# A change to a kernel

A Trainium2 kernel in raw Bass. Each change is traced through the code before it is run; then its result is given, and at the end why.

## The inputs

From the reference program:

~~~python
kernel_name = 'mk_hybrid_d1_jaxref_r8_07c625'
~~~

The reference program's inputs, by name, type and shape:

~~~text
L0_attn_a_x: float32 [16, 256, 128]
L0_attn_a_wq: float32 [128, 128]
L0_attn_a_wk: float32 [128, 128]
L0_attn_a_wv: float32 [128, 128]
L0_attn_b_w_q: float32 [16, 64, 128]
L0_attn_b_w_k: float32 [16, 64, 128]
L0_attn_b_w_v: float32 [16, 64, 128]
L0_attn_b_w_o: float32 [1024, 128]
L0_ffn_W1: float32 [8, 128, 512]
L0_ffn_b1: float32 [8, 512]
L0_ffn_W2: float32 [8, 512, 128]
L0_ffn_b2: float32 [8, 128]
L0_ffn_Wr: float32 [128, 8]
L0_ffn_br: float32 [8]
~~~

## The kernel

This version passes the check below. Parts that the changes do not touch are left out, as marked.

~~~python
from contextlib import ExitStack
import numpy as np
import concourse.bass as bass
from concourse import mybir
F32 = mybir.dt.float32
F32R = mybir.dt.float32r
BF16 = mybir.dt.bfloat16
I32 = mybir.dt.int32
ALU = mybir.AluOpType
ACT = mybir.ActivationFunctionType
AX = mybir.AxisListType
P = 128
NB, M, D = 16, 256, 128
TPB = M // P
NT = NB * TPB
H, DK = 16, 64
NPAIR = H // 2
E, F = 8, 512
FC = F // P
GROUPS = 2
GB = NB // GROUPS
GT = GB * TPB
NJ = GT + E - 1
NL = GROUPS * NJ
W1W = F + FC
W2W = FC * D + D
RING = 4
EPS = 1e-5
SCALE_A = float(1.0 / np.sqrt(np.float32(D)))
SCALE_B = float(1.0 / np.sqrt(np.float32(DK)))
MASKED, HIGHEST = -3.0e38, 3.4e38
YCHUNKS = ((0, 6), (6, 12), (12, 18), (18, NJ))
XCHUNKS = ((0, 4), (4, NJ))
C_ID, C_UP, C_ONE = 0, P, 2 * P
C_ZERO, C_MASK = 3 * P, 4 * P
C_E8 = 5 * P
C_SCAN = C_E8 + E
C_TILE = C_SCAN + E * GT
C_W = C_TILE + NJ * E
def one_pass(ap):
    return ap.bitcast(F32R)
def ds(i, n=1):
    return bass.ds(i, n)
def fixed(v):
    return isinstance(v, int)
def wait(eng, sem, value):
    if not fixed(value) or value > 0:
        eng.wait_ge(sem, value)
def turns(eng, body, first, last, n=2):
    assert first % n == 0 and last % n == 0
    with eng.Fori(first // n, last // n) as turn:
        for u in range(n):
            body(turn * n + u, u)
def peeled(body, first, last, n=2):
    for s in range(first, last):
        body(s, s % n)
def head_at(h):
    return h ^ 1
V_TURNS = {0: (0, 0), 2: (1, 0), 4: (0, 1), 9: (1, 1)}
def expert_steps(eng, step):
    second = NJ // RING * RING
    peeled(step, 0, 2 * RING, RING)
    turns(eng, step, 2 * RING, second, RING)
    peeled(step, second, second + RING, RING)
    turns(eng, step, second + RING, NL // RING * RING, RING)
    peeled(step, NL // RING * RING, NL + 5, RING)
def has(b, n=NB):
    return not fixed(b) or 0 <= b < n
def build(nc, x, wqk_a, wv_a, rope, w_q, w_k, wv_b, w_o, W1, b1t, W2, b2, Wr, br, cst, out):
    ctx = ExitStack()
    with ctx:
        def sb(name, shape, dt=F32):
            return ctx.enter_context(nc.sbuf_tensor(name, shape, dt))
        def sem(name):
            return ctx.enter_context(nc.semaphore(name))
        xs_dram = [nc.dram_tensor(f"xs_dram{g}", [P * NJ, D], F32, kind="Internal").ap() for g in range(GROUPS)]
        ys_dram = [nc.dram_tensor(f"ys_dram{g}", [P * NJ, D], F32, kind="Internal").ap() for g in range(GROUPS)]
        X = sb("X", [P, NT, D])
        CST = sb("CST", [P, C_W])
        ident = CST[:, C_ID:C_ID + P]
        upperb = sb("upperb", [P, P], BF16)
        onesb = sb("onesb", [P, P], BF16)
        half = sb("half", [P, TPB])
        WQK = sb("WQK", [P, 4, D])
        WVA = sb("WVA", [P, D])
        ROPE = sb("ROPE", [P, 2, 2 * M])
        QKh, QKl = (sb(n, [P, H, D]) for n in ("QKh", "QKl"))
        WVBh, WVBl = (sb(n, [P, H * DK]) for n in ("WVBh", "WVBl"))
        WO = sb("WO", [P, NPAIR, D])
        W1S = sb("W1S", [P, E, W1W])
        W2S = sb("W2S", [P, E, W2W])
        WRS = sb("WRS", [P, E])
        BRS = sb("BRS", [P, E])
        LN = {}
        for n in "AFB":
            LN[n] = {
                "stats": sb(f"stats{n}", [P, 2, TPB, 6]), "mv": sb(f"mv{n}", [P, 2, TPB, 2]),
                "var": sb(f"var{n}", [P, 2, TPB]), "rstd": sb(f"rstd{n}", [P, 2, TPB]),
                "out": LN["A"]["out"] if n == "B" else sb(f"ln{n}", [P, 2, TPB, D]),
                "s_stats": sem(f"ln{n}_stats"), "s_mv": sem(f"ln{n}_mv"), "s_var": sem(f"ln{n}_var"),
                "s_rstd": sem(f"ln{n}_rstd"), "s_out": sem(f"ln{n}_out"),
            }
        TOK = sb("TOK", [P, NT, D])
        XY = sb("XY", [P, NL, D])
        lent = XY[:, NJ:NL, :].rearrange("p j d -> p (j d)")
        xs1 = sb("xs1", [P, 2, D])
        w1b1 = sb("w1b1", [P, 2, W1W])
        xnT = sb("xnT", [P, 2, M])
        rot = w1b1[:, :, 0:2 * M]
        qks = lent[:, 4 * TPB * M:4 * TPB * M + 2 * M]
# ... lines 111 to 114 left out
        pTa = lent[:, 2 * TPB * M:4 * TPB * M].rearrange("p (a b m) -> p a b m", a=2, b=TPB)
        xh, xl = (sb(n, [P, 2, M]) for n in ("xh", "xl"))
        g0 = lent[:, 2 * H * DK:2 * H * DK + 2 * P].rearrange("p (a q) -> p a q", a=2)
        gh, gl = (sb(n, [P, 2, P]) for n in ("gh", "gl"))
# ... lines 119 to 121 left out
        pT1 = lent[:, 2 * H * DK + 2 * P:2 * H * DK + 4 * P].rearrange("p (a q) -> p a q", a=2)
        vh, vl = (sb(n, [P, 2, H * DK]) for n in ("vh", "vl"))
        v1 = lent[:, 0:2 * H * DK].rearrange("p (a c) -> p a c", a=2)
        yT = sb("yT", [P, 2, NPAIR, M])
        WQB = yT[0:DK, 0, :, :].rearrange("p a (c d) -> p (a c) d", c=2)
        WKB = yT[0:DK, 1, :, :].rearrange("p a (c d) -> p (a c) d", c=2)
        WVB = pb.rearrange("p a b -> p (a b)")[:, 0:H * DK]
# ... lines 129 to 132 left out
        LG = sb("LG", [P, NT, E])
        GATE = sb("GATE", [P, NT])
        POS = sb("POS", [P, NT], I32)
        TE = sb("TE", [P, NL], I32)
# ... lines 137 to 158 left out
        PS = ctx.enter_context(nc.psum_tensor("PS", [P, 8, 512], F32))
# ... lines 160 to 167 left out
        r_xT_ps, r_xT, r_tok, r_lg_ps, r_lg = (sem("r_" + n) for n in ("xT_ps", "xT", "tok", "lg_ps", "lg"))
# ... lines 169 to 177 left out
        b_comb, b_xT_ps, b_xT, b_xl, b_v_ps, b_v, b_vl, b_out_ps, b_x = (
            sem("b_" + n) for n in ("comb", "xT_ps", "xT", "xl", "v_ps", "v", "vl", "out_ps", "x"))
        b_g_ps, b_g, b_gl, b_s_ps, b_nb, b_exp, b_rinv, b_p, b_pT_ps, b_pTh, b_pT, b_av, b_y = (
            sem("b_h" + n) for n in ("g_ps", "g", "gl", "s_ps", "nb", "exp", "rinv", "p", "pT_ps", "pTh", "pT", "av", "y"))
        dve_waited, pool_waited = sem("dve_waited"), sem("pool_waited")
        x_done, s_out = sem("x_done"), sem("out_stored")
        block = ctx.enter_context(nc.Block())
        @block.sync
        def _(sp):
# ... lines 187 to 226 left out
            for q in range(8):
                sp.wait_ge(x_done, q + 1)
                sp.dma_start(ov[:, 4 * q:4 * q + 4, :], X[:, 4 * q:4 * q + 4, :]).then_inc(s_out, 16)
            sp.wait_ge(s_out, 8 * 16)
        @block.gpsimd
        def _(pool):
            nc.gpsimd.memset(XY[:, 0:NJ, :], 0.0).then_inc(s_zero, 1)
            pool.wait_ge(s_castb, 1)
            def rstd(ln, n, slot):
                pool.wait_ge(ln["s_var"], n + 1)
                nc.gpsimd.tensor_tensor(ln["rstd"][:, slot, :], ln["var"][:, slot, :], half[:, :],
                                        ALU.pow).then_inc(ln["s_rstd"], 1)
            def scatter(k, t):
                tile = GT * (k % GROUPS) + t
                nc.gpsimd.indirect_dma_start(
                    out=xs_dram[k % GROUPS], out_offset=bass.IndirectOffsetOnAxis(ap=POS[:, tile:tile + 1], axis=0),
                    in_=TOK[:, tile, :], in_offset=None).then_inc(scattered[k], 16)
            def before_scatters(k):
                pool.wait_ge(r_step, STEPS * (k + 1))
                pool.wait_ge(r_tok, GB * (k + 1))
                if k < GROUPS:
                    pool.wait_ge(s_xs0, 32)
                else:
                    for c in range(len(XCHUNKS)):
                        pool.wait_ge(xs_in[k - GROUPS][c], 16)
            def gather(k, t):
                tile = GT * (k % GROUPS) + t
                nc.gpsimd.indirect_dma_start(
                    out=TOK[:, tile, :], out_offset=None, in_=ys_dram[k % GROUPS],
                    in_offset=bass.IndirectOffsetOnAxis(ap=POS[:, tile:tile + 1], axis=0)
                ).then_inc(gathered[k] if k < 3 else last_gathered[t // 4], 16)
            def attn_a(s, u):
                if has(s):
                    rstd(LN["A"], s, u)
                if has(s - 4):
                    rstd(LN["F"], s - 4, u)
                b = s - 1
                if has(b):
                    pool.wait_ge(a_qks, b + 1)
                    wait(pool, a_rope, b)
                    if fixed(b) and b == 0:
                        pool.wait_ge(s_wa, 48)
                    nc.gpsimd.tensor_tensor(rot[:, 1, :], qks[:, :], ROPE[:, 1, :], ALU.mult).then_inc(a_sin, 1)
            peeled(attn_a, 0, 8)
            turns(pool, attn_a, 8, 14)
            for s in range(14, NB + 5):
                attn_a(s, s % 2)
                if s == 14:
# ... lines 275 to 283 left out
            def attn_b(s, u, more=None):
                hb, fb = s - 1, s - 2
                for h in range(H):
                    b, hh = (hb, h - 2) if h >= 2 else (fb, h - 2 + H)
                    if has(b):
                        pool.wait_ge(b_rinv, b * H + (hh + 1))
                        pool.sem_inc(pool_waited)
                        nc.gpsimd.tensor_scalar(pb[:, hh % 4, 0:P], pb[:, hh % 4, 0:P], rib[:, hh % 4, 0:1], 1.0,
                                                ALU.mult, ALU.mult)
                        nc.gpsimd.tensor_scalar(pb[:, hh % 4, P:3 * P], pb[:, hh % 4, P:3 * P], rib[:, hh % 4, 1:2],
                                                1.0, ALU.mult, ALU.mult).then_inc(b_p, 1)
                    if h == 11 and has(fb):
                        rstd(LN["F"], fb + NB, u)
                    if h == 6 and has(s):
                        rstd(LN["B"], s, u)
                    if more is not None:
                        more(h)
            def gather1(h):
                if h == 0:
                    pool.wait_ge(ys_out[1], 16 * len(YCHUNKS))
                gather(1, h)
            def scatter2(h):
                if h == 0:
                    before_scatters(2)
                scatter(2, h)
# ... lines 309 to 324 left out
        def _(act):
            def router_copies(n, tile, slot, bank):
                act.wait_ge(LN["F"]["s_out"], n + 1)
                nc.scalar.copy(TOK[:, ds(tile, TPB), :], LN["F"]["out"][:, slot, :, :]).then_inc(r_tok, 1)
                act.wait_ge(r_xT_ps, n + 1)
                wait(act, r_lg_ps, n - 1)
                nc.scalar.copy(fT[:, slot, :], PS[:, bank, 0:M]).then_inc(r_xT, 1)
            def attn_a(s, u):
                v = (u + 1) % 2
                b = s - 1
                if has(b):
                    act.wait_ge(a_xT_ps, b + 1)
                    wait(act, a_v_ps, b - 1)
                    nc.scalar.copy(xnT[:, v, :], PS[:, 4, 0:M]).then_inc(a_xT, 1)
                b = s - 5
                if has(b):
                    router_copies(b, TPB * b, v, 7)
                b = s - 3
                if has(b):
                    act.wait_ge(a_pT_ps, b + 1)
                    wait(act, a_out_ps, b - 1)
                    nc.scalar.copy(pTa[:, v, :, :], PS[:, 3, :].rearrange("p (t m) -> p t m", t=TPB)).then_inc(a_pT, 1)
                b = s - 1
                if has(b):
                    act.wait_ge(a_qk_ps, b + 1)
                    wait(act, a_sin, b)
                    nc.scalar.copy(qks[:, :], PS[:, 1, :]).then_inc(a_qks, 1)
                b = s - 2
                if has(b):
# ... lines 354 to 362 left out
                if has(b):
                    act.wait_ge(a_v_ps, b + 1)
                    wait(act, a_out_ps, b - 1)
                    nc.scalar.copy(va[:, v, :, :], PS[:, 5, 0:TPB * D].rearrange("p (t d) -> p t d", t=TPB)).then_inc(a_v, 1)
            def route(k):
                act.wait_ge(r_step, STEPS * k + SHIFT_STEP)
                nc.scalar.activation(r_ex[:, :, :], r_sh[:, :, :], ACT.Exp).then_inc(r_exp, 1)
            def experts(layer):
                n0 = NL * layer
                def ring(j):
                    return n0 if fixed(j) and j < 2 else n0 + (j - 1)
                def step(s, u):
                    w, v = u % 2, (u + 1) % 2
                    j = s - 2
                    if has(j, NL):
                        act.wait_ge(f_xT_ps, n0 + (j + 1))
                        wait(act, f_h_ps, ring(j))
                        nc.scalar.copy(xsT[:, w, :], PS[:, 2 + w, 0:P]).then_inc(f_xT, 1)
                    j = s - 3
                    if has(j, NL):
# ... lines 383 to 389 left out
            def attn_b(s, u):
                hb, fb, v = s - 1, s - 2, (u + 1) % 2
                for h in range(H):
                    if h % 2 == 0:
                        b, hh = (hb, h - 5) if h >= 5 else (fb, h - 5 + H)
                        if has(b):
                            pair = hh // 2
                            act.wait_ge(b_av, b * H + (hh + 1))
                            if pair == 0:
                                wait(act, b_out_ps, b - 1)
                            nc.scalar.copy(yT[:, v if b is hb else u, pair, :],
                                                  PS[:, 7, 0:M]).then_inc(b_y, 1)
                    if has(hb):
                        cnt = hb * H + h
                        act.wait_ge(b_g_ps, cnt + 1)
                        wait(act, b_s_ps, cnt - 1)
                        nc.scalar.copy(one_pass(gh[:, h % 2, :]), PS[:, 4 + h % 2, P:M])
                        nc.scalar.copy(g0[:, h % 2, :], PS[:, 4 + h % 2, 0:P]).then_inc(b_g, 1)
                        if h in V_TURNS:
                            i, c = V_TURNS[h]
                            act.wait_ge(b_v_ps, hb * 4 + (2 * c + i + 1))
                            if h == 0:
                                wait(act, b_av, (hb - 1) * H)
                            to = (one_pass(vh[:, v, :]), v1[:, v, :])[i]
                            nc.scalar.copy(to[:, c * 512:c * 512 + 512], PS[:, 6, :]).then_inc(b_v, 1)
                    b, hh = (hb, h - 3) if h >= 3 else (fb, h - 3 + H)
                    if has(b):
                        cnt = b * H + hh
                        act.wait_ge(b_pT_ps, cnt + 1)
                        wait(act, b_av, cnt - 1)
                        nc.scalar.copy(one_pass(pTh[:, hh % 2, :]), PS[:, 2 + hh % 2, 0:M]).then_inc(b_pTh, 1)
                    b, hh = (hb, h - 1) if h >= 1 else (fb, H - 1)
                    if has(b):
                        cnt = b * H + hh
                        act.wait_ge(b_nb, cnt + 1)
                        wait(act, b_pT_ps, cnt - 3)
                        wait(act, b_rinv, cnt - 3)
                        r = hh % 4
                        nc.scalar.activation(pb[:, r, 0:P], PS[:, hh % 2, 0:P], ACT.Exp, bias=nbb[:, r, 0:1],
                                             scale=-1.0, accum_out=rsb[:, r, 0:1])
                        nc.scalar.activation(pb[:, r, P:3 * P], PS[:, hh % 2, P:3 * P], ACT.Exp, bias=nbb[:, r, 1:2],
                                             scale=-1.0, accum_out=rsb[:, r, 1:2]).then_inc(b_exp, 1)
                    if h == 11 and has(s):
                        act.wait_ge(b_xT_ps, s + 1)
                        wait(act, b_s_ps, (s - 1) * H)
                        nc.scalar.copy(one_pass(xh[:, u, :]), PS[:, 6, 0:M])
                        nc.scalar.copy(xnT[:, u, :], PS[:, 6, 0:M]).then_inc(b_xT, 1)
                    if h == 13 and has(fb):
                        router_copies(fb + NB, TPB * fb, u, 6)
            peeled(attn_a, 0, 8)
            turns(act, attn_a, 8, 14)
            route(0)
            turns(act, attn_a, 14, 16)
            peeled(attn_a, 16, NB + 5)
            route(1)
            for q in range(4):
                act.wait_ge(b_qk_ps, q + 1)
                nc.scalar.copy(one_pass(QKh[:, 4 * q:4 * q + 4, :]),
                               PS[:, q, :].rearrange("p (h d) -> p h d", h=4)).then_inc(b_qk, 1)
            act.wait_ge(s_wb, 64)
            nc.scalar.copy(one_pass(WVBh[:, :]), WVB).then_inc(b_wv, 1)
            experts(0)
            peeled(attn_b, 0, 1)
# ... lines 453 to 461 left out
        def _(dve):
# ... lines 463 to 466 left out
            def bn_stats(ln, n, tile, slot):
                dve.sem_inc(dve_waited)
                for i in range(TPB):
                    last = nc.vector.bn_stats(ln["stats"][:, slot, i, :], X[:, ds(tile + i), :])
                last.then_inc(ln["s_stats"], 1)
            def bn_aggr(ln, n, slot):
                dve.wait_ge(ln["s_stats"], n + 1)
                dve.sem_inc(dve_waited)
                for i in range(TPB):
                    last = nc.vector.bn_aggr(ln["mv"][:, slot, i, :], ln["stats"][:, slot, i, :])
                last.then_inc(ln["s_mv"], 1)
            def norm_var(ln, n, slot):
                dve.wait_ge(ln["s_mv"], n + 1)
                nc.vector.tensor_scalar(ln["var"][:, slot, :], ln["mv"][:, slot, :, 1], EPS, None,
                                        ALU.add).then_inc(ln["s_var"], 1)
            def norm_stats(ln, n, tile, slot):
                bn_stats(ln, n, tile, slot)
                bn_aggr(ln, n, slot)
                norm_var(ln, n, slot)
            def norm_apply(ln, n, tile, slot):
                dve.wait_ge(ln["s_rstd"], n + 1)
                for i in range(TPB):
                    last = nc.vector.tensor_scalar(ln["out"][:, slot, i, :], X[:, ds(tile + i), :],
                                                   ln["mv"][:, slot, i, 0:1], ln["rstd"][:, slot, i:i + 1],
                                                   ALU.subtract, ALU.mult)
                last.then_inc(ln["s_out"], 1)
            def logits(n, tile, bank):
                dve.wait_ge(r_lg_ps, n + 1)
                nc.vector.tensor_tensor(LG[:, ds(tile, TPB), :],
                                        PS[:, bank, M:M + TPB * E].rearrange("p (t e) -> p t e", t=TPB),
                                        BRS[:, None, :].to_broadcast([P, TPB, E]), ALU.add).then_inc(r_lg, 1)
            def attn_a(s, u):
                v = (u + 1) % 2
# ... lines 500 to 512 left out
                if has(s):
                    if not fixed(s) or s >= 2:
                        dve.wait_ge(a_xT_ps, s - 1)
                    norm_stats(LN["A"], s, TPB * s, u)
                if has(b):
                    dve.wait_ge(a_x, b + 1)
                    wait(dve, r_tok, b - 1)
                    norm_stats(LN["F"], b, TPB * b, u)
                b = s - 3
                if has(b):
# ... lines 523 to 556 left out
            def route(k):
# ... lines 558 to 561 left out
                def then(ins):
                    done[0] += 1
                    ins.then_inc(r_step, 1)
                    dve.wait_ge(r_step, done[0])
                def over_e(ap):
                    return ap.unsqueeze(2).to_broadcast([P, GT, E])
                dve.wait_ge(r_lg, GB * (k + 1))
                then(nc.vector.reduce_max(r_mx[:, :], lg, AX.X))
                then(nc.vector.tensor_tensor(r_sh[:, :, :], lg, over_e(r_mx[:, :]), ALU.subtract))
# ... lines 571 to 615 left out
            def experts(layer):
                n0 = NL * layer
                def ring(j):
                    return n0 if fixed(j) and j < 2 else n0 + (j - 1)
                def step(s, u):
                    v, w, r = (u + 1) % 2, u % 2, u % RING
# ... lines 622 to 630 left out
                    if has(j, NL):
# ... lines 632 to 638 left out
                        nc.vector.tensor_copy(w1b1[:, w, :], W1S[:, ds(e), :])
                        wait(dve, f_y, n0 if fixed(j) and j < RING else n0 + (j - (RING - 1)))
                        nc.vector.tensor_copy(w2b2[:, (u - 2) % RING, :], W2S[:, ds(e), :]).then_inc(f_w, 1)
                    j = s
                    if has(j, NL):
                        for kk in range(GROUPS):
                            for c, (j0, _) in enumerate(XCHUNKS):
                                if fixed(j) and j == (kk * NJ if kk else j0):
                                    dve.wait_ge(xs_in[GROUPS * layer + kk][c], 16)
                        wait(dve, f_xT_ps, ring(j))
                        nc.vector.tensor_copy(xs1[:, w, :], XY[:, ds(j), :]).then_inc(f_in, 1)
                expert_steps(dve, step)
            def combine(tile, s_inc):
                for i in range(TPB):
                    last = nc.vector.scalar_tensor_tensor(
                        out=X[:, ds(tile + i), :], in0=TOK[:, ds(tile + i), :], scalar=GATE[:, ds(tile + i)],
                        in1=X[:, ds(tile + i), :], op0=ALU.mult, op1=ALU.add)
                if s_inc is not None:
                    last.then_inc(s_inc, 1)
            def attn_b(s, u):
                hb, fb, v = s - 1, s - 2, (u + 1) % 2
                for h in range(H):
                    b, hh = (hb, h - 2) if h >= 2 else (fb, h - 2 + H)
                    if has(b):
                        cnt = b * H + hh
                        dve.wait_ge(b_exp, cnt + 1)
                        wait(dve, b_p, cnt - 3)
                        nc.vector.reciprocal(rib[:, hh % 4, :], rsb[:, hh % 4, :]).then_inc(b_rinv, 1)
                    b, hh = (hb, h - 1) if h >= 1 else (fb, H - 1)
                    if has(b):
                        cnt = b * H + hh
                        dve.wait_ge(b_s_ps, cnt + 1)
                        dve.sem_inc(dve_waited)
                        for c0, c1, m in ((0, P, C_MASK), (P, 3 * P, C_ZERO)):
                            ps = PS[:, hh % 2, c0:c1]
                            last = nc.vector.tensor_tensor_reduce(
                                ps, ps, CST[:, m:m + c1 - c0], -SCALE_B, HIGHEST, ALU.add, ALU.min,
                                nbb[:, hh % 4, c0 // P:c0 // P + 1])
                        last.then_inc(b_nb, 1)
                    if has(hb):
                        dve.wait_ge(b_g, hb * H + (h + 1))
                        nc.vector.tensor_tensor(one_pass(gl[:, h % 2, :]), PS[:, 4 + h % 2, P:M], gh[:, h % 2, :],
                                                ALU.subtract).then_inc(b_gl, 1)
                    b, hh = (hb, h - 3) if h >= 3 else (fb, h - 3 + H)
                    if has(b):
                        cnt = b * H + hh
                        dve.wait_ge(b_pTh, cnt + 1)
                        nc.vector.tensor_tensor(one_pass(pTl[:, hh % 2, :]), PS[:, 2 + hh % 2, 0:M], pTh[:, hh % 2, :],
                                                ALU.subtract)
                        nc.vector.tensor_copy(pT1[:, hh % 2, :], PS[:, 2 + hh % 2, M:3 * P]).then_inc(b_pT, 1)
                    if h in (0, 4) and has(hb):
                        dve.wait_ge(b_v, hb * 4 + (h // 2 + 1))
                        c = slice(h // 4 * 512, h // 4 * 512 + 512)
                        nc.vector.tensor_tensor(one_pass(vl[:, v, c]), PS[:, 6, :], vh[:, v, c],
                                                ALU.subtract).then_inc(b_vl, 1)
                    if h == 8 and has(fb):
                        dve.wait_ge(b_out_ps, fb + 1)
                        nc.vector.tensor_tensor(X[:, ds(TPB * fb, TPB), :],
                                                PS[:, 6, 0:TPB * D].rearrange("p (t d) -> p t d", t=TPB),
                                                X[:, ds(TPB * fb, TPB), :], ALU.add).then_inc(b_x, 1)
                    if h == 9 and has(fb):
                        dve.wait_ge(b_x, fb + 1)
                        dve.wait_ge(r_tok, fb + (NB - 1))
                        bn_stats(LN["F"], fb + NB, TPB * fb, u)
                    if h == 10 and has(fb):
                        bn_aggr(LN["F"], fb + NB, u)
                    if h == 11 and has(fb):
                        norm_var(LN["F"], fb + NB, u)
                    if h == 12 and has(fb):
                        norm_apply(LN["F"], fb + NB, TPB * fb, u)
                    if h == 15 and has(fb):
                        logits(fb + NB, TPB * fb, 6)
                    if h == 3 and has(s):
                        if fixed(s) and s in (0, GB):
                            dve.wait_ge(gathered[s // GB], 16 * GT)
                        combine(TPB * s, b_comb)
                    if h == 4 and has(s):
                        dve.wait_ge(b_comb, s + 1)
                        wait(dve, b_xT_ps, s - 1)
                        bn_stats(LN["B"], s, TPB * s, u)
                    if h == 5 and has(s):
                        bn_aggr(LN["B"], s, u)
                    if h == 6 and has(s):
                        norm_var(LN["B"], s, u)
                    if h == 8 and has(s):
                        norm_apply(LN["B"], s, TPB * s, u)
                    if h == 12 and has(s):
                        dve.wait_ge(b_xT, s + 1)
                        nc.vector.tensor_tensor(one_pass(xl[:, u, :]), PS[:, 6, 0:M], xh[:, u, :],
                                                ALU.subtract).then_inc(b_xl, 1)
            peeled(attn_a, 0, 8)
            turns(dve, attn_a, 8, 14)
            route(0)
            turns(dve, attn_a, 14, 16)
            peeled(attn_a, 16, NB + 5)
            route(1)
            for q in range(4):
                dve.wait_ge(b_qk, q + 1)
                nc.vector.tensor_tensor(one_pass(QKl[:, 4 * q:4 * q + 4, :]),
                                        PS[:, q, :].rearrange("p (h d) -> p h d", h=4),
                                        QKh[:, 4 * q:4 * q + 4, :], ALU.subtract).then_inc(b_qkl, 1)
            dve.wait_ge(b_wv, 1)
            nc.vector.tensor_tensor(one_pass(WVBl[:, :]), WVB, WVBh[:, :], ALU.subtract).then_inc(b_qkl, 1)
            experts(0)
            peeled(attn_b, 0, 1)
# ... lines 744 to 753 left out
            for q in range(8):
                if q >= 4:
                    dve.wait_ge(last_gathered[q - 4], 64)
                for b in range(2):
                    combine(4 * q + TPB * b, x_done if b == 1 else None)
        @block.tensor
        def _(pe):
            mm, tr = nc.tensor.matmul, nc.tensor.transpose
            def split(ps, lhs, rhs):
                mm(ps, one_pass(lhs[0]), one_pass(rhs[0]), start=True, stop=False)
                mm(ps, one_pass(lhs[0]), one_pass(rhs[1]), start=False, stop=False)
                return mm(ps, one_pass(lhs[1]), one_pass(rhs[0]), start=False, stop=True)
            def router_T(n, slot, bank):
                pe.wait_ge(LN["F"]["s_out"], n + 1)
                for i in range(TPB):
                    last = tr(PS[:, bank, i * P:(i + 1) * P], LN["F"]["out"][:, slot, i, :], ident)
                last.then_inc(r_xT_ps, 1)
            def router(n, slot, bank):
                pe.wait_ge(r_xT, n + 1)
                for i in range(TPB):
                    last = mm(PS[:, bank, M + i * E:M + (i + 1) * E], fT[:, slot, i * P:(i + 1) * P], WRS[:, :],
                              start=True, stop=True)
                last.then_inc(r_lg_ps, 1)
            def attn_a(s, u):
                v = (u + 1) % 2
                b = s - 1
                if has(b):
                    pe.wait_ge(LN["A"]["s_out"], b + 1)
                    wait(pe, a_xT, b)
                    for i in range(TPB):
                        last = tr(PS[:, 4, i * P:(i + 1) * P], LN["A"]["out"][:, v, i, :], ident)
                    last.then_inc(a_xT_ps, 1)
                b = s - 5
                if has(b):
                    if fixed(b) and b == 0:
                        pe.wait_ge(s_wr, 32)
                    wait(pe, r_lg, b)
                    router_T(b, v, 7)
                b = s - 3
                if has(b):
                    pe.wait_ge(a_exp, b + 1)
                    wait(pe, a_pT, b)
                    for kc in range(TPB):
                        for i in range(TPB):
                            last = tr(PS[:, 3, kc * M + i * P:kc * M + (i + 1) * P],
                                      pa[:, v, i, kc * P:(kc + 1) * P], ident)
                    last.then_inc(a_pT_ps, 1)
                b = s - 1
                if has(b):
# ... lines 803 to 807 left out
                    for i in range(2):
                        for w in range(2):
                            last = mm(PS[:, i, w * M:(w + 1) * M], WQK[:, 2 * w + i, :], xnT[:, v, :],
                                      start=True, stop=True)
                    last.then_inc(a_qk_ps, 1)
# ... lines 813 to 821 left out
                if has(b):
                    wait(pe, a_v, b)
                    for i in range(TPB):
                        last = mm(PS[:, 5, i * D:(i + 1) * D], xnT[:, v, i * P:(i + 1) * P], WVA[:, :],
                                  start=True, stop=True)
                    last.then_inc(a_v_ps, 1)
# ... lines 828 to 835 left out
                                      va[:, v, kc, :], start=kc == 0, stop=kc == TPB - 1)
                    last.then_inc(a_out_ps, 1)
                b = s - 5
                if has(b):
                    router(b, v, 7)
            def route(k):
                pe.wait_ge(r_step, STEPS * k + HOT_STEP)
                bank = 7 if k < GROUPS else 6
                if k >= GROUPS:
                    pe.wait_ge(b_xl, 10 if k == 2 else NB)
                hot = r_hot[:, :, :].rearrange("p e t -> p (e t)")
                mm(PS[:, bank, 0:E * GT], upperb[:, :], hot, start=True, stop=True)
                mm(PS[:, bank, E * GT:2 * E * GT], onesb[:, :], hot, start=True, stop=True).then_inc(r_pre_ps, 1)
                pe.wait_ge(r_step, STEPS * k + READ_STEP)
            def experts(layer):
                n0 = NL * layer
                def ring(j):
                    return n0 if fixed(j) and j < 2 else n0 + (j - 1)
                def step(s, u):
                    v, w, r = (u + 1) % 2, u % 2, u % RING
                    j = s - 1
                    if has(j, NL):
                        n = n0 + j
                        pe.wait_ge(f_in, n + 1)
                        wait(pe, f_xT, ring(j))
                        tr(PS[:, 2 + v, 0:P], xs1[:, v, :], ident).then_inc(f_xT_ps, 1)
                    j = s - 3
                    if has(j, NL):
# ... lines 864 to 881 left out
            def attn_b(s, u):
                hb, fb, v = s - 1, s - 2, (u + 1) % 2
                def scores(b, hh, slot):
                    cnt = b * H + hh
                    pe.wait_ge(b_g, cnt + 1)
                    pe.wait_ge(b_gl, cnt + 1)
                    wait(pe, b_exp, cnt - 1)
                    ps = PS[:, hh % 2, :]
                    mm(ps[:, 0:P], g0[:, hh % 2, :], xnT[:, slot, 0:P], start=True, stop=True)
                    split(ps[:, P:3 * P], (gh[:, hh % 2, :], gl[:, hh % 2, :]), (xh[:, slot, :], xl[:, slot, :])
                          ).then_inc(b_s_ps, 1)
                def transposes(b, hh):
                    cnt = b * H + hh
                    pe.wait_ge(b_p, cnt + 1)
                    wait(pe, b_pT, cnt - 1)
                    for c in range(3):
                        last = tr(PS[:, 2 + hh % 2, c * P:(c + 1) * P], pb[:, hh % 4, c * P:(c + 1) * P], ident)
                    last.then_inc(b_pT_ps, 1)
                def product(b, hh, slot):
                    cnt = b * H + hh
                    pe.wait_ge(b_pT, cnt + 1)
                    if hh in (0, H // 2):
                        pe.wait_ge(b_v, b * 4 + (2 if hh == 0 else 4))
                        pe.wait_ge(b_vl, b * 2 + (1 if hh == 0 else 2))
                    if hh % 2 == 0:
                        wait(pe, b_y, b * NPAIR + hh // 2)
                    head = head_at(hh)
                    q = DK * (head % 2)
                    c = slice((head - 1) * DK if q else head * DK, (head + 1) * DK)
                    split(PS[0:q + DK, 7, 0:M], (vh[:, slot, c], vl[:, slot, c]), (pTh[:, hh % 2, :], pTl[:, hh % 2, :]))
                    c = slice(head * DK, (head + 1) * DK)
                    last = mm(PS[q:q + DK, 7, P:M], v1[:, slot, c], pT1[:, hh % 2, :],
                              start=False, stop=True, skip_group_check=True)
                    last.then_inc(b_av, 1)
                for h in range(H):
                    if has(hb):
                        cnt = hb * H + h
                        if h == 0:
                            pe.wait_ge(b_xT, hb + 1)
                            pe.wait_ge(b_xl, hb + 1)
                        wait(pe, b_g, cnt - 1)
                        wait(pe, b_gl, cnt - 1)
                        split(PS[:, 4 + h % 2, 0:M], (QKh[:, head_at(h), :], QKl[:, head_at(h), :]), (xh[:, v, :], xl[:, v, :])
                              ).then_inc(b_g_ps, 1)
                        if h in V_TURNS:
                            i, c = V_TURNS[h]
                            if h == 0 and has(s - 3):
                                pe.wait_ge(r_lg, s + (NB - 2))
                            if h > 0:
                                pe.wait_ge(b_v, hb * 4 + (2 * c + i))
                                pe.wait_ge(b_vl, hb * 2 + (1 if h < 9 else 2))
                            if h == 9 and has(fb):
                                pe.wait_ge(b_x, fb + 1)
                            split(PS[:, 6, :], [x_[:, v, i * P:(i + 1) * P] for x_ in (xh, xl)],
                                  [w_[:, c * 512:(c + 1) * 512] for w_ in (WVBh, WVBl)]).then_inc(b_v_ps, 1)
                    if h >= 1 and has(hb):
                        scores(hb, h - 1, v)
                    if h == 0 and has(fb):
                        scores(fb, H - 1, u)
                    if h >= 3 and has(hb):
                        transposes(hb, h - 3)
                    if h < 3 and has(fb):
                        transposes(fb, h - 3 + H)
                    if h >= 4 and has(hb):
                        product(hb, h - 4, v)
                    if h < 4 and has(fb):
                        product(fb, h - 4 + H, u)
                    if h in (6, 7) and has(fb):
                        i = h - 6
                        if i == 0:
                            pe.wait_ge(b_y, fb * NPAIR + NPAIR)
                            if has(hb):
                                pe.wait_ge(b_v, hb * 4 + 3)
                                pe.wait_ge(b_vl, hb * 2 + 2)
                        for pair in range(NPAIR):
                            last = mm(PS[:, 6, i * D:(i + 1) * D], yT[:, u, pair, i * P:(i + 1) * P], WO[:, pair, :],
                                      start=pair == 0, stop=pair == NPAIR - 1)
                        if i == 1:
                            last.then_inc(b_out_ps, 1)
                    if h == 11 and has(s):
                        pe.wait_ge(LN["B"]["s_out"], s + 1)
                        if has(hb):
                            pe.wait_ge(b_v, hb * 4 + 4)
                        for i in range(TPB):
                            last = tr(PS[:, 6, i * P:(i + 1) * P], LN["B"]["out"][:, u, i, :], ident)
                        last.then_inc(b_xT_ps, 1)
                    if h == 13 and has(fb):
                        if has(s):
                            pe.wait_ge(b_xl, s + 1)
                        router_T(fb + NB, u, 6)
                    if h == 14 and has(fb):
                        router(fb + NB, u, 6)
            pe.wait_ge(s_cst, 16)
            pe.wait_ge(s_castb, 1)
            peeled(attn_a, 0, 8)
            turns(pe, attn_a, 8, 14)
            route(0)
            turns(pe, attn_a, 14, 16)
            peeled(attn_a, 16, NB + 5)
            route(1)
            pe.wait_ge(s_wb, 64)
# ... lines 983 to 997 left out
STEPS, SHIFT_STEP, HOT_STEP, READ_STEP = 28, 2, 6, 9
_OUT = (NB, M, D)
# ... lines 1000 to 1018 left out
def kernel(**inputs):
# ... lines 1020 to 1044 left out
    args = [nc.dram_tensor(n, v.shape, mybir.dt.from_np(v.dtype), kind="ExternalInput").ap()
            for n, v in arrays.items()]
    out = nc.dram_tensor("out_dram", _OUT, F32, kind="ExternalOutput").ap()
# ... lines 1048 to 1051 left out
~~~

## The check

Each version is built for the chip and then run in the instruction-level simulator with its race detector on. The run must end, and the outputs must be finite and agree with the reference within bounds. A version can fail by a data race, a semaphore race, a deadlock, NaN or inf, wrong values, a read of memory that it has not written, or a refusal by the build. The simulator fills memory that was never written with NaN and refuses most reads of bytes that still belong to an earlier tile.

## Change 1, to the kernel above

~~~diff
--- before.py
+++ after.py
@@ -56,7 +56,7 @@
         body(s, s % n)
 def head_at(h):
     return h ^ 1
-V_TURNS = {0: (0, 0), 2: (1, 0), 4: (0, 1), 9: (1, 1)}
+VT, VW = 8, M
 def expert_steps(eng, step):
     second = NJ // RING * RING
     peeled(step, 0, 2 * RING, RING)
@@ -292,7 +292,7 @@
                                                 ALU.mult, ALU.mult)
                         nc.gpsimd.tensor_scalar(pb[:, hh % 4, P:3 * P], pb[:, hh % 4, P:3 * P], rib[:, hh % 4, 1:2],
                                                 1.0, ALU.mult, ALU.mult).then_inc(b_p, 1)
-                    if h == 11 and has(fb):
+                    if h == 12 and has(fb):
                         rstd(LN["F"], fb + NB, u)
                     if h == 6 and has(s):
                         rstd(LN["B"], s, u)
@@ -405,13 +405,13 @@
                         wait(act, b_s_ps, cnt - 1)
                         nc.scalar.copy(one_pass(gh[:, h % 2, :]), PS[:, 4 + h % 2, P:M])
                         nc.scalar.copy(g0[:, h % 2, :], PS[:, 4 + h % 2, 0:P]).then_inc(b_g, 1)
-                        if h in V_TURNS:
-                            i, c = V_TURNS[h]
-                            act.wait_ge(b_v_ps, hb * 4 + (2 * c + i + 1))
+                        if h < VT:
+                            act.wait_ge(b_v_ps, hb * VT + (h + 1))
                             if h == 0:
                                 wait(act, b_av, (hb - 1) * H)
-                            to = (one_pass(vh[:, v, :]), v1[:, v, :])[i]
-                            nc.scalar.copy(to[:, c * 512:c * 512 + 512], PS[:, 6, :]).then_inc(b_v, 1)
+                            to = (one_pass(vh[:, v, :]), v1[:, v, :])[h % 2]
+                            nc.scalar.copy(to[:, h // 2 * VW:(h // 2 + 1) * VW], PS[:, 4 + h % 2, M:2 * M]
+                                           ).then_inc(b_v, 1)
                     b, hh = (hb, h - 3) if h >= 3 else (fb, h - 3 + H)
                     if has(b):
                         cnt = b * H + hh
@@ -429,12 +429,12 @@
                                              scale=-1.0, accum_out=rsb[:, r, 0:1])
                         nc.scalar.activation(pb[:, r, P:3 * P], PS[:, hh % 2, P:3 * P], ACT.Exp, bias=nbb[:, r, 1:2],
                                              scale=-1.0, accum_out=rsb[:, r, 1:2]).then_inc(b_exp, 1)
-                    if h == 11 and has(s):
+                    if h == 12 and has(s):
                         act.wait_ge(b_xT_ps, s + 1)
                         wait(act, b_s_ps, (s - 1) * H)
-                        nc.scalar.copy(one_pass(xh[:, u, :]), PS[:, 6, 0:M])
-                        nc.scalar.copy(xnT[:, u, :], PS[:, 6, 0:M]).then_inc(b_xT, 1)
-                    if h == 13 and has(fb):
+                        nc.scalar.copy(one_pass(xh[:, u, :]), PS[:, 4, M:2 * M])
+                        nc.scalar.copy(xnT[:, u, :], PS[:, 4, M:2 * M]).then_inc(b_xT, 1)
+                    if h == 14 and has(fb):
                         router_copies(fb + NB, TPB * fb, u, 6)
             peeled(attn_a, 0, 8)
             turns(act, attn_a, 8, 14)
@@ -686,25 +686,25 @@
                         nc.vector.tensor_tensor(one_pass(pTl[:, hh % 2, :]), PS[:, 2 + hh % 2, 0:M], pTh[:, hh % 2, :],
                                                 ALU.subtract)
                         nc.vector.tensor_copy(pT1[:, hh % 2, :], PS[:, 2 + hh % 2, M:3 * P]).then_inc(b_pT, 1)
-                    if h in (0, 4) and has(hb):
-                        dve.wait_ge(b_v, hb * 4 + (h // 2 + 1))
-                        c = slice(h // 4 * 512, h // 4 * 512 + 512)
-                        nc.vector.tensor_tensor(one_pass(vl[:, v, c]), PS[:, 6, :], vh[:, v, c],
+                    if h < VT and h % 2 == 0 and has(hb):
+                        dve.wait_ge(b_v, hb * VT + (h + 1))
+                        c = slice(h // 2 * VW, (h // 2 + 1) * VW)
+                        nc.vector.tensor_tensor(one_pass(vl[:, v, c]), PS[:, 4, M:2 * M], vh[:, v, c],
                                                 ALU.subtract).then_inc(b_vl, 1)
-                    if h == 8 and has(fb):
+                    if h == 9 and has(fb):
                         dve.wait_ge(b_out_ps, fb + 1)
                         nc.vector.tensor_tensor(X[:, ds(TPB * fb, TPB), :],
                                                 PS[:, 6, 0:TPB * D].rearrange("p (t d) -> p t d", t=TPB),
                                                 X[:, ds(TPB * fb, TPB), :], ALU.add).then_inc(b_x, 1)
-                    if h == 9 and has(fb):
+                    if h == 10 and has(fb):
                         dve.wait_ge(b_x, fb + 1)
                         dve.wait_ge(r_tok, fb + (NB - 1))
                         bn_stats(LN["F"], fb + NB, TPB * fb, u)
-                    if h == 10 and has(fb):
+                    if h == 11 and has(fb):
                         bn_aggr(LN["F"], fb + NB, u)
-                    if h == 11 and has(fb):
+                    if h == 12 and has(fb):
                         norm_var(LN["F"], fb + NB, u)
-                    if h == 12 and has(fb):
+                    if h == 13 and has(fb):
                         norm_apply(LN["F"], fb + NB, TPB * fb, u)
                     if h == 15 and has(fb):
                         logits(fb + NB, TPB * fb, 6)
@@ -724,7 +724,7 @@
                         norm_apply(LN["B"], s, TPB * s, u)
                     if h == 12 and has(s):
                         dve.wait_ge(b_xT, s + 1)
-                        nc.vector.tensor_tensor(one_pass(xl[:, u, :]), PS[:, 6, 0:M], xh[:, u, :],
+                        nc.vector.tensor_tensor(one_pass(xl[:, u, :]), PS[:, 4, M:2 * M], xh[:, u, :],
                                                 ALU.subtract).then_inc(b_xl, 1)
             peeled(attn_a, 0, 8)
             turns(dve, attn_a, 8, 14)
@@ -842,7 +842,7 @@
                 pe.wait_ge(r_step, STEPS * k + HOT_STEP)
                 bank = 7 if k < GROUPS else 6
                 if k >= GROUPS:
-                    pe.wait_ge(b_xl, 10 if k == 2 else NB)
+                    pe.wait_ge(r_lg, GB * (k + 1))
                 hot = r_hot[:, :, :].rearrange("p e t -> p (e t)")
                 mm(PS[:, bank, 0:E * GT], upperb[:, :], hot, start=True, stop=True)
                 mm(PS[:, bank, E * GT:2 * E * GT], onesb[:, :], hot, start=True, stop=True).then_inc(r_pre_ps, 1)
@@ -900,9 +900,9 @@
                 def product(b, hh, slot):
                     cnt = b * H + hh
                     pe.wait_ge(b_pT, cnt + 1)
-                    if hh in (0, H // 2):
-                        pe.wait_ge(b_v, b * 4 + (2 if hh == 0 else 4))
-                        pe.wait_ge(b_vl, b * 2 + (1 if hh == 0 else 2))
+                    if hh % 4 == 0:
+                        pe.wait_ge(b_v, b * VT + (hh // 2 + 2))
+                        pe.wait_ge(b_vl, b * (VT // 2) + (hh // 4 + 1))
                     if hh % 2 == 0:
                         wait(pe, b_y, b * NPAIR + hh // 2)
                     head = head_at(hh)
@@ -921,19 +921,25 @@
                             pe.wait_ge(b_xl, hb + 1)
                         wait(pe, b_g, cnt - 1)
                         wait(pe, b_gl, cnt - 1)
-                        split(PS[:, 4 + h % 2, 0:M], (QKh[:, head_at(h), :], QKl[:, head_at(h), :]), (xh[:, v, :], xl[:, v, :])
-                              ).then_inc(b_g_ps, 1)
-                        if h in V_TURNS:
-                            i, c = V_TURNS[h]
-                            if h == 0 and has(s - 3):
-                                pe.wait_ge(r_lg, s + (NB - 2))
-                            if h > 0:
-                                pe.wait_ge(b_v, hb * 4 + (2 * c + i))
-                                pe.wait_ge(b_vl, hb * 2 + (1 if h < 9 else 2))
-                            if h == 9 and has(fb):
-                                pe.wait_ge(b_x, fb + 1)
-                            split(PS[:, 6, :], [x_[:, v, i * P:(i + 1) * P] for x_ in (xh, xl)],
-                                  [w_[:, c * 512:(c + 1) * 512] for w_ in (WVBh, WVBl)]).then_inc(b_v_ps, 1)
+                        if 2 <= h < VT + 2:
+                            pe.wait_ge(b_v, hb * VT + (h - 1))
+                            if h % 2 == 0:
+                                pe.wait_ge(b_vl, hb * (VT // 2) + h // 2)
+                        if h == 14 and has(s):
+                            pe.wait_ge(b_xT, s + 1)
+                            pe.wait_ge(b_xl, s + 1)
+                        if h < VT:
+                            i, c = h % 2, slice(h // 2 * VW, (h // 2 + 1) * VW)
+                            split(PS[:, 4 + i, M:2 * M], [x_[:, v, i * P:(i + 1) * P] for x_ in (xh, xl)],
+                                  [w_[:, c] for w_ in (WVBh, WVBl)]).then_inc(b_v_ps, 1)
+                    if h == 12 and has(s):
+                        pe.wait_ge(LN["B"]["s_out"], s + 1)
+                        for i in range(TPB):
+                            last = tr(PS[:, 4, M + i * P:M + (i + 1) * P], LN["B"]["out"][:, u, i, :], ident)
+                        last.then_inc(b_xT_ps, 1)
+                    if has(hb):
+                        split(PS[:, 4 + h % 2, 0:M], (QKh[:, head_at(h), :], QKl[:, head_at(h), :]),
+                              (xh[:, v, :], xl[:, v, :])).then_inc(b_g_ps, 1)
                     if h >= 1 and has(hb):
                         scores(hb, h - 1, v)
                     if h == 0 and has(fb):
@@ -946,30 +952,21 @@
                         product(hb, h - 4, v)
                     if h < 4 and has(fb):
                         product(fb, h - 4 + H, u)
-                    if h in (6, 7) and has(fb):
-                        i = h - 6
-                        if i == 0:
+                    if 5 <= h < 9 and has(fb):
+                        i = (h - 5) // 2
+                        if h == 5:
                             pe.wait_ge(b_y, fb * NPAIR + NPAIR)
-                            if has(hb):
-                                pe.wait_ge(b_v, hb * 4 + 3)
-                                pe.wait_ge(b_vl, hb * 2 + 2)
-                        for pair in range(NPAIR):
+                            if has(s - 3):
+                                pe.wait_ge(r_lg, s + (NB - 2))
+                        for k in range(NPAIR // 2):
+                            pair = (h - 5) % 2 * (NPAIR // 2) + k
                             last = mm(PS[:, 6, i * D:(i + 1) * D], yT[:, u, pair, i * P:(i + 1) * P], WO[:, pair, :],
                                       start=pair == 0, stop=pair == NPAIR - 1)
-                        if i == 1:
+                        if h == 8:
                             last.then_inc(b_out_ps, 1)
-                    if h == 11 and has(s):
-                        pe.wait_ge(LN["B"]["s_out"], s + 1)
-                        if has(hb):
-                            pe.wait_ge(b_v, hb * 4 + 4)
-                        for i in range(TPB):
-                            last = tr(PS[:, 6, i * P:(i + 1) * P], LN["B"]["out"][:, u, i, :], ident)
-                        last.then_inc(b_xT_ps, 1)
-                    if h == 13 and has(fb):
-                        if has(s):
-                            pe.wait_ge(b_xl, s + 1)
+                    if h == 14 and has(fb):
                         router_T(fb + NB, u, 6)
-                    if h == 14 and has(fb):
+                    if h == 15 and has(fb):
                         router(fb + NB, u, 6)
             pe.wait_ge(s_cst, 16)
             pe.wait_ge(s_castb, 1)
~~~

### Trace

1. Hunks in order.
- `V_TURNS` goes; `VT, VW = 8, 256`.
- Pool: `rstd(LN["F"])` moves from h=11 to h=12.
- ACT: V copies at h=0..7 from `PS[:, 4 + h % 2, M:2*M]`, 256 columns, `b_v` now 8 per batch.
- ACT: xh/xnT copies move to h=12 and read `PS[:, 4, M:2*M]`; `router_copies` moves to h=14.
- DVE: vl subtract at h=0,2,4,6 from bank 4's upper half (`b_vl` 4 per batch); X add to h=9; LN F chain to h=10..13.
- DVE: xl at h=12 reads bank 4's upper half.
- PE `route`: the `b_xl` wait becomes `r_lg >= GB*(k+1)`.
- PE `product`: new `b_v`/`b_vl` counts at hh%4==0.
- PE head loop: V split into bank 4+h%2 upper half, xT transposes into bank 4 at h=12, then the G split into the lower half.
- PE out projection spread over h=5..8; `router_T` at h=14, `router` at h=15.

2. Banks 4 and 5 now hold two tenants. The Trainium skill, page PSUM — Partial Sum Buffer, states that two engines on one bank × quadrant collide even on disjoint columns, reads against reads included. It also states that matmuls complete in program order. All accesses span 128 partitions, so each is checked by bank. A `start=True` clears the bank's bits, not its data. V's group (three matmuls) finishes before G's begins, so the sums are intact.

3. PE writes to bank h%2+4 against earlier readers, hb=0. At h=0 (cnt=0) PE waits `b_xT>=1` and `b_xl>=1`, covering the xT reads. At h=2 it waits `b_g>=1`, `b_gl>=1`, `b_v>=1`, `b_vl>=1`: the g copy, gl, V copy and vl of h=0 are all done. At h=3 `b_v>=2` covers h=1's copy. At h=8 `b_v>=7`, `b_vl>=4`; at h=9 `b_v>=8`. At h=12 the transposes follow `b_g>=11`, `b_gl>=11` (h=10's readers). At h=14 `b_xT` and `b_xl >= s+1` cover the h=12 readers. For hb=15, h=9, `b_v>=128`, which is the total. PE is ordered after the old readers.

4. Readers against the G split that follows in the same bank. ACT at h waits `b_g_ps>=cnt+1` before the g copies, and the V copy follows that wait, so PE has finished both groups. At h=12 the xT copy follows the `b_g_ps` wait of h=12 when `has(hb)`; for s=0 no G split exists. DVE's vl waits on `b_v`, and xl on `b_xT`, both raised after that. PE against readers closes.

5. Does ACT read a bank while DVE reads it? ACT at h=0:
`copy(g0, PS[:,4,0:P]).then_inc(b_g, 1)`, then `wait_ge(b_v_ps, 1)`, then `copy(to[:, 0:256], PS[:, 4, M:2*M]).then_inc(b_v, 1)`.
DVE at h=0:
`wait_ge(b_g, 1)`, then `tensor_tensor(gl, PS[:, 4, P:M], gh, subtract).then_inc(b_gl, 1)`.
`b_v_ps` is already 1, since the V split precedes the G split. So the increment of `b_g` releases DVE's read of bank 4 at the moment ACT starts its V copy from bank 4. ACT has no `b_gl` wait before that copy, and DVE has no `b_v` wait before gl; its `b_v` wait comes later, before vl. Nothing orders the two. In the earlier version the V copy read bank 6, which gl never touches. This is a ScalarE read with a VectorE read on one bank and all four quadrants, disjoint columns, which step 2's page names as a collision. It first occurs at s=1, h=0, and repeats for h=0..7 of all 16 batches (bank 5 for odd h).

6. The same question at h=12. ACT's xh/xnT copies read `PS[:,4,M:2M]`; DVE's gl of h=12 reads `PS[:,4,P:M]` after `b_g>=cnt+1`. Between them ACT waits `b_pT_ps`, `b_av`, `b_nb>=cnt` (head 11), `b_rinv`. DVE raises `b_nb` for head 11 just before gl of h=12, so gl is not covered. The PE-side waits reach `b_gl>=cnt` only (`scores` of head 11), which is h=11's gl. A second unordered pair on bank 4, met later than step 5's.

7. `product` counts. hh=0: `b_v>=2`, `b_vl>=1`, columns 0:256 of vh, v1, vl. Heads 0..3 use columns up to 256: head_at(0)=1 gives `slice(0,128)`; hh=2 gives head 3, `slice(128,256)`. hh=12: `b_v>=8`, `b_vl>=4`, columns 768:1024. The counts match 8 and 4 per batch. Product hh=0 runs at h=4 and needs ACT h=1; hh=12 runs at the next h=0. Overwrite of slot v: ACT's `b_av >= (hb-1)*H` at h=0 covers all products of batch hb-2, and vl follows through `b_v`.

8. Bank 6. Out projection: h=5 pairs 0..3 of i=0 with start, h=6 pairs 4..7 with stop, h=7,8 likewise for i=1. No other bank 6 write lies between. `b_y >= fb*8+8` at h=5: ACT's yT copies run at even h with hh=h+11 for h<5, so h=4 gives hh=15, pair 7, waiting on `b_av` from PE's h=3 product. It is reachable. `r_lg >= s+14`: logits number (s-3)+16 brings the count to s+14, done at h=15 of step s-1, and it follows the fT copy through `r_xT`. `router_T` at h=14 waits LN F `s_out`, raised at DVE h=13, after the X add at h=9 and its `b_x` wait. `router` waits `r_xT`, after ACT's read of 0:M. `route(2)` waits `r_lg>=24`, eight phase-B logits; the placement of the call is left out.

9. Deadlock on the moved chains. Pool h=12: waits `b_rinv` of head 10, then `s_var`. DVE h=12 issues that reciprocal, then `norm_var`, then waits `b_xT`. DVE's pT step at h=12 needs head 9's transposes, which need `b_p` from Pool h=11: available. ACT's xT copy at h=12 needs `b_nb` of head 11, issued early in DVE h=12, after PE's `scores` at h=12, which need only h=11's g. DVE h=13 waits `rstd` from Pool h=12. PE h=14 waits `b_xl` (DVE h=12) and `s_out` (DVE h=13). ACT h=14 waits `r_xT_ps` from PE h=14; PE h=15's G split waits only `b_g` of h=13, and `scores` of head 14 waits `b_g` from early ACT h=14. DVE h=15 logits waits `router` at the end of PE h=15, whose waits are on earlier DVE items. No cycle appears.

10. Operands. V output is 256 fp32 columns inside one bank; lhs 128 columns of xh/xl, rhs 256 columns of WVBh/WVBl. The transposes write 256:384 and 384:512. No new memory is allocated. xh slot u overwrite keeps `b_s_ps >= (s-1)*H`, after which PE's V splits of batch s-2 are complete in order.

11. Weighing. Counts, accumulation and liveness close. The open finding is steps 5 and 6: ACT and DVE read bank 4 or 5 with no semaphore between them, first at s=1, h=0. The Trainium skill does not say whether the race detector reports a read against a read on disjoint columns, so a pass stays possible. The forecast is a PSUM bank conflict.

Verdict before the run: it fails with a data race (chance of passing: 36 in 100).

### Result

The version failed with a data race.

~~~text
PsumBankConflict: PSUM bank conflict (core 0): DVE READ(PS) and the earlier Activation READ(PS) both use PSUM bank 4, partitions 0-31, and nothing orders them: the earlier instruction is Activation instruction #370 and engine DVE is only synchronized with Activation instructions through #369.
Prior Instruction I-2065 : ACT TensorCopy wait:S[b_v_ps]>=1 out=[dt.float32r@vh_set:[[2048, 128], [1, 256]]] in=[dt.float32@PS_set+2304:[[4096, 128], [1, 256]]]  update:S[b_v]++1
Current Instruction I-6162 : DVE TensorTensor wait:S[b_hg]>=1 out=[dt.float32r@gl_set:[[256, 128], [1, 128]]] in=[dt.float32@PS_set+2176:[[4096, 128], [1, 128]], dt.float32@gh_set:[[256, 128], [1, 128]]] op=AluOpType.subtract  update:S[b_hgl]++1
~~~

## Trying a fix

Step 5 is confirmed: ACT I-2065 is the V copy (`b_v_ps>=1`, offset 2304) and DVE I-6162 is gl (`b_hg>=1`, offset 2176), both in bank 4. ACT must wait on `b_gl` before the V copies and before step 6's xT copies.

~~~diff
--- before.py
+++ after.py
@@ -408,4 +408,5 @@
                         if h < VT:
                             act.wait_ge(b_v_ps, hb * VT + (h + 1))
+                            act.wait_ge(b_gl, cnt + 1)
                             if h == 0:
                                 wait(act, b_av, (hb - 1) * H)
@@ -433,4 +434,6 @@
                         act.wait_ge(b_xT_ps, s + 1)
                         wait(act, b_s_ps, (s - 1) * H)
+                        if has(hb):
+                            act.wait_ge(b_gl, hb * H + (h + 1))
                         nc.scalar.copy(one_pass(xh[:, u, :]), PS[:, 4, M:2 * M])
                         nc.scalar.copy(xnT[:, u, :], PS[:, 4, M:2 * M]).then_inc(b_xT, 1)
~~~

Each ACT read of an upper half now follows the same head's gl; vl and xl already follow `b_v` and `b_xT`. DVE reaches gl needing only `b_g` of this head, `scores` of the head before and earlier exps, so the waits close no printed cycle. At s=0 there is no gl, hence the guard. The remaining risk is the first use of bank 4 after the experts, or a left-out line; both look small beside the closed pairs. Chance of passing: 84 in 100.

The patched version passed the check.

The pass confirms the pair of step 5 as the reported fault. The wait at h=12 was never tested alone, and the patched version was not run on a chip. The patch cures the race and gives up the overlap of gl with the V and xT copies. The forecast's "needing only" is false: before gl, DVE also passes `wait(dve, b_p, cnt - 3)`, which Pool raises, and all its earlier waits.

## Why change 1 failed

The rule comes from the Trainium skill, page PSUM — Partial Sum Buffer: two engines may not access one bank × quadrant at once, reads and disjoint columns included. It reports error status 1004 and mostly wrong data for colliding readers on trn2, so a chip would be harmed where the reads overlap (not run). Before the change, the V and xh/xnT copies read bank 6, which gl never touches.

The trace in hindsight. Step 5 decided it. Step 6's pair holds against the code, though no run shows it; the patched version orders it too.

Step 9 has three false phrases, none changing its no-cycle finding:
- "need only h=11's g": `scores` of head 11 also waits `b_gl >= hb*16+12` and `b_exp >= hb*16+10`.
- "waits only `b_g` of h=13": the split also waits `b_gl >= hb*16+14`.
- "whose waits are on earlier DVE items": `router` waits `r_xT`, which ACT raises.

Step 8's `route(2)` check rested on a left-out call site. The message settles step 11's doubt: the detector reports a read against a read on disjoint columns of one bank.

To carry over. When a change packs a second result into a PSUM bank that already holds one, list every TensorE, ScalarE and VectorE access to that bank and check that semaphores order each cross-engine pair that shares a 32-partition quadrant, reads against reads and disjoint columns included. A reader released by an increment is ordered after the instruction that carries it, but the increment does not order it after the next one on that engine.
